# A change to a kernel

A Trainium2 kernel in Tile. Each change is traced through the code before it is run; then its result is given, and at the end why.

## The inputs

From the reference program:

~~~python
kernel_name = 'mk_conv_attn_hybrid_d2_conv_nchw256_68f6f3'
~~~

The reference program's inputs, by name, type and shape:

~~~text
x: float32 [2, 256, 64, 64]
L0_conv_W_in: float32 [256, 512]
L0_conv_conv_w: float32 [256, 4]
L0_conv_conv_b: float32 [256]
L0_conv_W_x: float32 [256, 48]
L0_conv_W_dt: float32 [16, 256]
L0_conv_b_dt: float32 [256]
L0_conv_A_log: float32 [256, 16]
L0_conv_D: float32 [256]
L0_conv_W_out: float32 [256, 256]
L1_attn_ln_gamma: float32 [256]
L1_attn_ln_beta: float32 [256]
L1_attn_f_in_proj_w: float32 [1024, 256]
L1_attn_f_conv_w: float32 [512, 1, 4]
L1_attn_f_conv_b: float32 [512]
L1_attn_f_x_proj_w: float32 [48, 512]
L1_attn_f_dt_proj_w: float32 [512, 16]
L1_attn_f_dt_proj_b: float32 [512]
L1_attn_f_A_log: float32 [512, 16]
L1_attn_f_D: float32 [512]
L1_attn_f_out_proj_w: float32 [256, 512]
L1_attn_b_in_proj_w: float32 [1024, 256]
L1_attn_b_conv_w: float32 [512, 1, 4]
L1_attn_b_conv_b: float32 [512]
L1_attn_b_x_proj_w: float32 [48, 512]
L1_attn_b_dt_proj_w: float32 [512, 16]
L1_attn_b_dt_proj_b: float32 [512]
L1_attn_b_A_log: float32 [512, 16]
L1_attn_b_D: float32 [512]
L1_attn_b_out_proj_w: float32 [256, 512]
L1_ffn_Wr: float32 [256, 8]
L1_ffn_br: float32 [8]
L1_ffn_W1: float32 [8, 256, 256]
L1_ffn_b1: float32 [8, 256]
L1_ffn_g1: float32 [8, 256]
L1_ffn_be1: float32 [8, 256]
L1_ffn_m1: float32 [8, 256]
L1_ffn_v1: float32 [8, 256]
L1_ffn_W2: float32 [8, 256, 256]
L1_ffn_b2: float32 [8, 256]
L1_ffn_g2: float32 [8, 256]
L1_ffn_be2: float32 [8, 256]
L1_ffn_m2: float32 [8, 256]
L1_ffn_v2: float32 [8, 256]
L1_ffn_Wo: float32 [8, 256, 256]
L1_ffn_bo: float32 [8, 256]
~~~

## The kernel

This version passes the check below. Parts that the changes do not touch are left out, as marked.

~~~python
from contextlib import ExitStack
import concourse.bass as bass
import concourse.tile as tile
from concourse import mybir
from concourse.masks import make_identity
from concourse._compat import with_exitstack
F32 = mybir.dt.float32
AF = mybir.ActivationFunctionType
ALU = mybir.AluOpType
AX = mybir.AxisListType
P = 128
NB, C, L = 2, 256, 4096
KC = C // P
T = 512
# ... lines 15 to 24 stand in the diff
M_B, M_G, M_BE, M_M, M_V = range(5)
class Scan:
    def __init__(self, params, w, din, batch, layer, flip):
        self.params, self.din, self.nj = params, din, din // P
        self.batch, self.layer, self.flip = batch, layer, flip
        self.w = w
    def cols(self, c):
        c = NCH - 1 - c if self.flip else c
        return slice(c * T, (c + 1) * T)
class Slots:
    def __init__(self):
        self.at = {}
    def put(self, slot, queue, fn):
        self.at.setdefault((slot, queue), []).append(fn)
    def run(self, slot, queue):
        for fn in self.at.pop((slot, queue), []):
            fn()
    def drain(self, upto):
        for slot in range(upto):
            for queue in ("sp", "pe", "act", "dve", "pool"):
                self.run(slot, queue)
@with_exitstack
def hybrid_kernel(ctx: ExitStack, tc: tile.TileContext, a: dict, out: bass.AP):
    nc = tc.nc
    PSUM = bass.MemoryType.PSUM
    DRAM = bass.MemoryType.DRAM
    const = ctx.enter_context(tc.tile_pool(name="const", bufs=1))
    drp = ctx.enter_context(tc.tile_pool(name="drp", bufs=1, space=DRAM))
    ident = const.tile([P, P], F32, name="ident")
    make_identity(nc, ident)
    mean_w = const.tile([P, P], F32, name="mean_w")
    nc.vector.memset(mean_w, 1.0 / C)
    one_col = const.tile([P, 1], F32, name="one_col")
    nc.vector.memset(one_col, 1.0)
    eps5 = const.tile([P, 1], F32, name="eps5")
    nc.vector.memset(eps5, 1e-5)
    eps10 = const.tile([P, 1], F32, name="eps10")
# ... lines 62 to 75 left out
    t_dram = [drp.tile([P, KC, L], F32, name=f"t_dram{b}") for b in range(NB)]
    n2_dram = [drp.tile([P, NCH, KC, T], F32, name=f"n2_dram{b}") for b in range(NB)]
    def rsqrt(dst, src, eps, scale=1.0):
        nc.scalar.activation(dst, src, AF.Ln, bias=eps, scale=scale)
        nc.scalar.activation(dst, dst, AF.Exp, scale=-0.5)
    def centred(pool, psp, x, tag):
        n = x.shape[2]
        ps = psp.tile([P, T], F32, tag="ps", name=f"mean_{tag}")
        for k in range(KC):
            nc.tensor.matmul(ps[:, :n], mean_w, x[:, k, :], start=(k == 0), stop=(k == KC - 1))
        cen = pool.tile([P, KC, T], F32, tag="cen", name=f"cen_{tag}")
        nc.vector.tensor_tensor(
            cen, x, ps.rearrange("p (o t) -> p o t", o=1).to_broadcast([P, KC, T]), ALU.subtract
        )
        sq = pool.tile([P, KC, T], F32, tag="sq", name=f"sq_{tag}")
        nc.scalar.activation(sq, cen, AF.Square)
        var = psp.tile([P, T], F32, tag="ps", name=f"var_{tag}")
        for k in range(KC):
            nc.tensor.matmul(var, mean_w, sq[:, k, :], start=(k == 0), stop=(k == KC - 1))
        return cen, sq, var
    def over_channels(t):
        return t.rearrange("p (o t) -> p o t", o=1).to_broadcast([P, KC, T])
    with ExitStack() as st:
        wp = st.enter_context(tc.tile_pool(name="wp", bufs=1))
        wk = st.enter_context(tc.tile_pool(name="wk", bufs=1))
# ... lines 101 to 113 stand in the diff
        g16 = const.tile([P, P // 8], F32, name="g16")
        nc.vector.tensor_reduce(g16, ident.rearrange("p (g k) -> p g k", k=8), AX.X, ALU.add)
        nc.vector.tensor_scalar(
            blk8, g16.rearrange("p (g o) -> p g o", o=1).to_broadcast([P, P // 8, 8]),
# ... lines 118 to 124 stand in the diff
                nc.sync.dma_start(vec, job.params["vec"])
                w["vec"] = vec
                w["in"] = wp.tile([P, KC, 2 * job.din], F32, tag="w_in", name=f"w_in_{tag}")
                nc.sync.dma_start(w["in"], job.params["W_in"].rearrange("(k p) n -> p k n", p=P))
                w["x"] = wp.tile([P, nj, P], F32, tag="w_x", name=f"w_x_{tag}")
# ... lines 130 to 139 stand in the diff
                w["a"] = wp.tile([P, nj, NS], F32, tag="w_a", name=f"w_a_{tag}", bufs=2)
# ... lines 141 to 157 stand in the diff
            st6 = wp.tile([P, KC, NCH, nc.vector.BN_STATS_DIM], F32, tag="st6", name=f"st6_{b}")
            return st6
        def group_norm(st6, jobs_of, tag):
            mv = wk.tile([P, KC, 2], F32, tag="mv", name=f"mv_{tag}")
            for k in range(KC):
                nc.vector.bn_aggr(mv[:, k, :], st6[:, k, :, :].rearrange("p c s -> p (c s)"))
            mean, var = mv[:, :, 0], mv[:, :, 1]
            ps = psp.tile([P, T], F32, tag="ps", name=f"gm_{tag}")
            nc.tensor.matmul(ps[:, :KC], blk8, mean, start=True, stop=True)
            dm = wk.tile([P, KC], F32, tag="dm", name=f"dm_{tag}")
            nc.vector.tensor_tensor(dm, mean, ps[:, :KC], ALU.subtract)
            nc.vector.tensor_tensor(dm, dm, dm, ALU.mult)
            nc.vector.tensor_tensor(dm, dm, var, ALU.add)
            nc.tensor.matmul(ps[:, KC : 2 * KC], blk8, dm, start=True, stop=True)
            gs = wp.tile([P, KC], F32, tag="gn_s", name=f"gn_s_{tag}", bufs=2)
            rsqrt(gs, ps[:, KC : 2 * KC], eps5)
            gb = wp.tile([P, KC], F32, tag="gn_b", name=f"gn_b_{tag}", bufs=2)
            nc.vector.scalar_tensor_tensor(gb, ps[:, :KC], -1.0, gs, ALU.mult, ALU.mult)
            jobs_of.gs, jobs_of.gb = gs, gb
        l0 = dict(W_in=a["l0_W_in"], W_x=a["l0_W_x"], W_dt=a["l0_W_dt"], W_out=a["l0_W_out"], vec=a["l0_vec"])
        lf, lb = (
            {k: a[f"{d}_{k}"] for k in ("W_in", "W_x", "W_dt", "W_out", "vec")} for d in "fb"
        )
        kinds = [(l0, {}, 256, 0, False), (lf, {}, 512, 1, False), (lb, {}, 512, 1, True)]
        jobs = [Scan(p, w, d, b, layer, flip) for p, w, d, layer, flip in kinds for b in range(NB)]
        steps = [(job, c) for job in jobs for c in range(NCH)]
        cks = [{} for _ in steps]
        tags = [f"{n}_{c}" for n in range(len(jobs)) for c in range(NCH)]
        def norm(i, s0, sl):
            (job, c), ck, tag = steps[i], cks[i], tags[i]
            s = job.cols(c)
            b = job.batch
            def alloc():
                ck["nx"] = wk.tile([P, KC, T], F32, tag="nx", name=f"nx_{tag}", bufs=2)
            if job.flip:
# ... lines 193 to 195 left out
                sl.put(s0, "sp", load)
                return
            def load_x():
                alloc()
                ck["x"] = wk.tile([P, KC, T], F32, tag="x", name=f"x_{tag}")
                src = t_dram[b] if job.layer else a["x"][b].rearrange("(k p) l -> p k l", p=P)
                nc.sync.dma_start(ck["x"], src[:, :, s])
            sl.put(max(s0 - 4, 0), "sp", load_x)
            if job.layer == 0:
                def scale():
                    for k in range(KC):
                        nc.scalar.activation(
                            ck["nx"][:, k, :], ck["x"][:, k, :], AF.Identity,
                            bias=job.gb[:, k : k + 1], scale=job.gs[:, k : k + 1],
                        )
                sl.put(s0, "act", scale)
                return
            def mean():
                ck["ps"] = psp.tile([P, T], F32, tag="ps", name=f"mean_{tag}")
# ... lines 215 to 218 left out
            def centre():
                ck["cen"] = wk.tile([P, KC, T], F32, tag="cen", name=f"cen_{tag}")
                nc.vector.tensor_tensor(ck["cen"], ck["x"], over_channels(ck["ps"]), ALU.subtract)
            def square():
                ck["n1"] = wk.tile([P, KC, T], F32, tag="n1", name=f"n1_{tag}")
# ... lines 224 to 230 left out
            def roots():
                ck["r1"] = psp.tile([P, T], F32, tag="ps", name=f"r1_{tag}")
                rsqrt(ck["r1"], ck["var"], eps5)
                rsqrt(ck["var"], ck["var"], eps10, scale=1.0 + 1e-5)
            def divide():
                nc.vector.tensor_tensor(ck["n1"], ck["cen"], over_channels(ck["r1"]), ALU.mult)
                nc.vector.tensor_tensor(ck["cen"], ck["cen"], over_channels(ck["var"]), ALU.mult)
            def add():
                nc.gpsimd.tensor_tensor(ck["x"], ck["x"], ck["n1"], ALU.add)
            def affine():
                for k in range(KC):
                    nc.scalar.activation(
                        ck["nx"][:, k, :], ck["cen"][:, k, :], AF.Identity,
                        bias=lngb[:, 1, k : k + 1], scale=lngb[:, 0, k : k + 1],
                    )
            def store():
                nc.sync.dma_start(n2_dram[b][:, c, :, :], ck["nx"])
                nc.sync.dma_start(t_dram[b][:, :, s], ck["x"])
            for d, queue, fn in (
                (0, "pe", mean), (1, "dve", centre), (2, "act", square), (3, "pe", variance),
                (4, "act", roots), (5, "dve", divide), (6, "pool", add), (6, "act", affine),
                (7, "sp", store),
            ):
                sl.put(s0 + d, queue, fn)
        def in_proj(job, ck, m, name):
            ps = psp.tile([P, T], F32, tag="ps", name=name)
            for k in range(KC):
                rhs = ck["nx"][:, k, ::-1] if job.flip else ck["nx"][:, k, :]
                nc.tensor.matmul(
                    ps, job.w["in"][:, k, m * P : (m + 1) * P], rhs,
# ... lines 261 to 270 stand in the diff
            def xs(j):
                ps = {}
                def pe():
                    ps[0] = in_proj(job, ck, j, f"xs_{tag}_{j}")
                def act():
                    if j == 0 and c:
                        nc.scalar.copy(job.xs[:, :, 0:3], job.xs[:, :, T : T + 3])
                    nc.scalar.copy(job.xs[:, j, 3:], ps[0])
                return pe, act, None
            def conv(j):
                v = {}
                def pe():
                    v["ps"] = psp.tile([P, T], F32, tag="ps", name=f"conv_{tag}_{j}")
                    for k in range(4):
                        nc.tensor.matmul(
                            v["ps"], w["conv"][:, j, k, :], job.xs[:, j, k : k + T],
                            start=(k == 0), stop=(k == 3),
                        )
                def act():
                    if j == 0:
                        nc.scalar.preload_act_table_set("exp_and_others")
                    v["th"] = wk.tile([P, T], F32, tag="th", name=f"thx_{tag}_{j}", bufs=3)
# ... lines 293 to 301 stand in the diff
                v = {}
                def pe():
# ... lines 304 to 310 stand in the diff
                    ck["dbc"] = wk.tile([P, T], F32, tag="dbc", name=f"dbc_{tag}")
                    nc.scalar.activation(ck["dbc"], v["ps"], AF.Identity, bias=one_row)
                    ck["bc"] = bcd.tile([2, NS, T], F32, tag="bc", name=f"bcd_{tag}")
                    nc.sync.dma_start(
                        ck["bc"].rearrange("h s t -> (h s) t"), ck["dbc"][DTR + 1 : DTR + 1 + 2 * NS, :]
                    )
                return pe, act, None
            def softplus(j):
                v = {}
                def pe():
                    v["ps"] = psp.tile([P, T], F32, tag="ps", name=f"dt_{tag}_{j}")
                    nc.tensor.matmul(
                        v["ps"], w["dt"][:, j * P : (j + 1) * P], ck["dbc"], start=True, stop=True
                    )
                def act():
                    if j == 0:
                        nc.scalar.preload_act_table_set("natural_log_exp_and_others")
                    v["th"] = wk.tile([P, T], F32, tag="th", name=f"sp_{tag}_{j}", bufs=3)
                    nc.scalar.activation(v["th"], v["ps"], AF.Abs)
# ... lines 330 to 340 stand in the diff
                    v["ps"] = in_proj(job, ck, nj + j, f"z_{tag}_{j}")
                def act():
                    if j == 0:
                        nc.scalar.preload_act_table_set("exp_and_others")
# ... lines 345 to 360 stand in the diff
                order = [f(j) for f in (xs, conv) for j in range(nj)]
            else:
                order = [xs(0), xs(1), conv(0), xs(2), conv(1), xs(3), conv(2), conv(3)]
            for n, fns in enumerate(order):
                put(s0 + n // rate, fns)
            s0 += len(order) // rate
            put(s0 + 2, x_proj())
            s0 += 4
            for j in range(nj):
                put(s0 + j // rate, softplus(j))
            s0 += nj // rate
            if i + 1 < len(steps):
                norm(i + 1, s0, sl)
                s0 += 6 if steps[i + 1][0].layer and not steps[i + 1][0].flip else 1
            for j in range(nj):
                put(s0 + j, gate(j))
            return s0 + nj + 2
        quads = [
# ... lines 379 to 474 stand in the diff
            v = {}
            def load():
                v["x"] = wk.tile([P, KC, T], F32, tag="xr", name=f"xr_{tag}")
                src = t_dram[b] if job.layer else a["x"][b].rearrange("(k p) l -> p k l", p=P)
                nc.sync.dma_start(v["x"], src[:, :, s])
            def project(m):
# ... lines 481 to 487 stand in the diff
                x = v["x"][:, m, :]
                x = x[:, ::-1] if job.flip else x
                nc.vector.tensor_tensor(x, v[m], x, ALU.add)
            sl.put(max(s0 - 3, 0), "sp", load)
            for m in range(KC):
                sl.put(s0 + m, "pe", lambda m=m: project(m))
                sl.put(s0 + m + 2, "dve", lambda m=m: add(m))
            sl.put(s0 + KC + 2, "sp", lambda: nc.sync.dma_start(t_dram[b][:, :, s], v["x"]))
        st6 = stats_of(0)
        for q in range(4):
            t = bqp.tile([P, KC, 2, T], F32, tag="bq", name=f"gx_{q}")
            nc.sync.dma_start(
                t, a["x"][0].rearrange("(k p) (q l) -> p q k l", p=P, q=4)[:, q].rearrange("p k (h t) -> p k h t", h=2)
            )
            for k in range(KC):
                for h in range(2):
                    nc.vector.bn_stats(st6[:, k, 2 * q + h, :], t[:, k, h, :])
        group_norm(st6, jobs[0], "0")
        sl = Slots()
        norm(0, 4, sl)
        sl.drain(20)
# ... lines 509 to 527 stand in the diff
                prepare(i + 1, 4 if wide else 0, sl, 1 if wide or steps[i + 1][0].nj == 2 else 2)
            if i < 4:
                def chunk_stats(k, c=c):
                    v = {}
                    def load():
                        v["x"] = wk.tile([P, KC, T], F32, tag="cen", name=f"xst_{c}_{k}")
                        nc.sync.dma_start(
                            v["x"],
                            a["x"][1].rearrange("(k p) l -> p k l", p=P)[:, :, (2 * c + k) * T : (2 * c + k + 1) * T],
                        )
                    def stat():
                        for kk in range(KC):
                            nc.vector.bn_stats(st6[:, kk, 2 * c + k, :], v["x"][:, kk, :])
                    return load, stat
                if i == 0:
                    st6 = stats_of(1)
                for k in range(2):
                    load, stat = chunk_stats(k)
                    sl.put(4 + 6 * k, "sp", load)
                    sl.put(7 + 6 * k, "dve", stat)
# ... lines 548 to 614 stand in the diff
    with ExitStack() as st:
        mw = st.enter_context(tc.tile_pool(name="mw", bufs=1))
        mk = st.enter_context(tc.tile_pool(name="mk", bufs=2))
        ps_o = st.enter_context(tc.tile_pool(name="ps_o", bufs=1, space=PSUM))
        psp = st.enter_context(tc.tile_pool(name="psm", bufs=4, space=PSUM))
        wr = mw.tile([P, KC, E], F32, name="wr")
        nc.sync.dma_start(wr, a["Wr"].rearrange("(k p) e -> p k e", p=P))
        br = mw.tile([1, E], F32, name="br")
        nc.sync.dma_start(br, a["br"])
        bn = mw.tile([P, 2, 5, E, KC], F32, name="bn")
        nc.sync.dma_start(bn, a["bn"])
        bo = mw.tile([E, C], F32, name="bo")
        nc.sync.dma_start(bo, a["bo"])
        we = {}
        for e in range(E):
            for name in ("W1", "W2", "Wo"):
                we[name, e] = mw.tile([P, KC, C], F32, name=f"{name}_{e}")
                nc.sync.dma_start(we[name, e], a[name][e].rearrange("(k p) n -> p k n", p=P))
        nc.vector.tensor_scalar(wr, wr, 1.0 / NB, None, ALU.mult)
        ones_row = mw.tile([1, P], F32, name="ones_row")
        nc.vector.memset(ones_row, 1.0)
        sel = mw.tile([E, E, P], F32, name="sel")
        nc.vector.tensor_copy(
            sel, ident[:E, :E].rearrange("p (e o) -> p e o", o=1).to_broadcast([E, E, P])
# ... lines 639 to 642 left out
        of = mw.tile([P, 2, E, KC], F32, name="of")
        rsqrt(sc, bn[:, :, M_V], eps3)
        nc.vector.tensor_tensor(sc, sc, bn[:, :, M_G], ALU.mult)
        nc.vector.tensor_tensor(of, bn[:, :, M_B], bn[:, :, M_M], ALU.subtract)
        nc.vector.tensor_tensor(of, of, sc, ALU.mult)
        nc.vector.tensor_tensor(of, of, bn[:, :, M_BE], ALU.add)
        def tokens(i):
            s = slice(i * T, (i + 1) * T)
            xs, ns = [], []
            for b in range(NB):
                x = mk.tile([P, KC, T], F32, tag="x", name=f"x_{i}{b}", bufs=4)
                nc.sync.dma_start(x, t_dram[b][:, :, s])
                cen, _, var = centred(mk, psp, x, f"m{i}{b}")
                r = mk.tile([P, T], F32, tag="r", name=f"r_{i}{b}")
                rsqrt(r, var, eps5)
                n = mk.tile([P, KC, T], F32, tag="n", name=f"n_{i}{b}", bufs=4)
                nc.vector.tensor_tensor(n, cen, over_channels(r), ALU.mult)
                xs.append(x)
                ns.append(n)
            return xs, ns
        def route(i, ns):
            q = T // P
            ps = psp.tile([P, q, E], F32, tag="ps", name=f"lg_{i}")
# ... lines 666 to 674 left out
            nc.vector.tensor_reduce(mx, ps, AX.X, ALU.max)
            w = mk.tile([P, q, E], F32, tag="w", name=f"w_{i}")
            wide = [P, q, E]
            nc.vector.tensor_tensor(
                w, ps, mx.rearrange("p (q o) -> p q o", o=1).to_broadcast(wide), ALU.subtract
            )
            nc.scalar.activation(w, w, AF.Exp)
            sm = mk.tile([P, q], F32, tag="sm", name=f"sm_{i}")
            nc.vector.tensor_reduce(sm, w, AX.X, ALU.add)
            nc.vector.reciprocal(sm, sm)
            nc.vector.tensor_tensor(
                w, w, sm.rearrange("p (q o) -> p q o", o=1).to_broadcast(wide), ALU.mult
            )
            pt = psp.tile([P, T], F32, tag="ps", name=f"wt_{i}")
            for t in range(q):
                nc.tensor.transpose(pt[:E, t * P : (t + 1) * P], w[:, t, :], ident)
            wt = mk.tile([E, T], F32, tag="wt", name=f"wts_{i}")
            nc.scalar.copy(wt, pt[:E, :])
            return wt
        def layer(x, w, l, e, tag):
            h = mk.tile([P, KC, T], F32, tag=f"h{l}", name=f"h{l}_{tag}")
            for m in range(KC):
                ps = psp.tile([P, T], F32, tag="ps", name=f"hp{l}_{tag}_{m}")
# ... lines 698 to 702 left out
                nc.scalar.activation(
                    h[:, m, :], ps, AF.Relu,
                    bias=of[:, l, e, m : m + 1], scale=sc[:, l, e, m : m + 1],
# ... lines 706 to 711 left out
        for i in range(NCH):
# ... lines 713 to 719 left out
            for e in range(E):
                wps = psp.tile([P, T], F32, tag="ps", name=f"wb_{i}_{e}")
                nc.tensor.matmul(wps, sel[:, e, :], wt, start=True, stop=True)
                wb = mk.tile([P, T], F32, tag="wb", name=f"wbs_{i}_{e}")
                nc.vector.tensor_copy(wb, wps)
                h1 = [layer(ns[b], we["W1", e], 0, e, f"{i}_{e}_{b}") for b in range(NB)]
                h2 = [layer(h1[b], we["W2", e], 1, e, f"{i}_{e}_{b}") for b in range(NB)]
                for b in range(NB):
                    nc.vector.tensor_tensor(h2[b], h2[b], over_channels(wb), ALU.mult)
                    for m in range(KC):
                        for k in range(KC):
                            nc.tensor.matmul(
                                y[:, b, m, :], we["Wo", e][:, k, m * P : (m + 1) * P], h2[b][:, k, :],
                                start=False, stop=(e == E - 1 and k == KC - 1),
                            )
                if e == E // 2 and i + 1 < NCH:
                    ready = prepare(i + 1)
            for b in range(NB):
                o = mk.tile([P, KC, T], F32, tag="o", name=f"o_{i}{b}")
                nc.vector.tensor_tensor(o, y[:, b], xs[b], ALU.add)
                nc.sync.dma_start(
                    out[b].rearrange("(k p) l -> p k l", p=P)[:, :, i * T : (i + 1) * T], o
                )
def kernel(**inputs):
    import numpy as np
    import concourse.bacc as bacc
    from concourse.bass_utils import run_bass_kernel_spmd
    g = {k: np.asarray(v) for k, v in inputs.items()}
    def parts(v):
# ... lines 749 to 756 stand in the diff
        o[:, DTR + 1 : DTR + 1 + 2 * NS] = w[:, DTR:]
        return o
    def dt_rows(w, b):
        o = np.zeros((P, w.shape[1]), w.dtype)
        o[:DTR] = w
# ... lines 762 to 791 stand in the diff
    )
    ffn = {k[7:]: v for k, v in g.items() if k.startswith("L1_ffn_")}
    for k in ("Wr", "W1", "W2", "Wo", "bo"):
        arrays[k] = ffn[k]
    arrays["br"] = ffn["br"].reshape(1, E)
    bn = np.stack([np.stack([ffn[f"{n}{l}"] for n in ("b", "g", "be", "m", "v")]) for l in (1, 2)])
    arrays["bn"] = bn.reshape(2, 5, E, KC, P).transpose(4, 0, 1, 2, 3)
    arrays = {f"in_{k}": np.ascontiguousarray(v) for k, v in arrays.items()}
    nc = bacc.Bacc("TRN2", target_bir_lowering=False, num_devices=1)
    aps = {
        k[3:]: nc.dram_tensor(k, v.shape, mybir.dt.from_np(v.dtype), kind="ExternalInput").ap()
        for k, v in arrays.items()
    }
    out = nc.dram_tensor("out_0", (NB, C, L), F32, kind="ExternalOutput").ap()
    with tile.TileContext(nc) as tc:
        hybrid_kernel(tc, aps, out)
    r = run_bass_kernel_spmd(nc, [arrays], core_ids=[0])
    return r.results[0]["out_0"].reshape(g["x"].shape)
~~~

## The check

Each version is built for the chip and then run in the instruction-level simulator with its race detector on. The run must end, and the outputs must be finite and agree with the reference within bounds. A version can fail by a data race, a semaphore race, a deadlock, NaN or inf, wrong values, a read of memory that it has not written, or a refusal by the build. The simulator fills memory that was never written with NaN and refuses most reads of bytes that still belong to an earlier tile. Tile gives a tile its slot at its first write; tiles of one tag take their slots in the order in which the code first writes them, while other ready work may be reordered; a deadlock over slots is found when the kernel is built. The race detector takes semaphore waits and drains, with what follows from them, as order. Queue order serves between TensorE's matmuls and transposes, except in the row-tile case below; on another engine it does not order a compute instruction's write after an earlier compute instruction's read, whatever the distance. It also counts as data races, when nothing orders them, two engines on one PSUM bank and 32-partition quadrant, reads included; two matmuls from different row tiles of one tiling mode into one bank and quadrant; and two Pool instructions in which different Q7 cores both read or both write the same 16 partitions, the cores being counted from each operand's start partition. A wait on an engine's compute instruction covers its earlier compute instructions. Most reads of SBUF or PSUM bytes last written under another tensor's name are refused, padding included.

## Change 1, to the kernel above

~~~diff
--- before.py
+++ after.py
@@ -15,10 +15,12 @@
 NCH = L // T
 NS = 16
 DTR = 16
-QN = NS // 2
-TILES = [(r, col, (col - r) % 2) for r, col in ((0, 0), (1, 1), (0, 1), (1, 0))]
+QN = 8
+SG = 4
+CG = P // SG
 POOL_C = {0: 2, 2: 4, 3: 5, 5: 7}
 POOL_AT = {0: "b3", 1: "c0 b4 b5", 3: "c2 b6", 4: "c3 b7", 6: "c5 b8 b9", 7: "b10"}
+POOL_AT_2 = {**POOL_AT, 6: "c5 b8", 7: "b9 b10"}
 E = 8
 V_CW, V_CB, V_DB, V_D, V_A = 0, 4, 5, 6, 7
 NV = V_A + NS
@@ -101,13 +103,17 @@
         bcp = st.enter_context(tc.tile_pool(name="bcp", bufs=4))
         bcd = st.enter_context(tc.tile_pool(name="bcd", bufs=2, space=DRAM))
         bqp = st.enter_context(tc.tile_pool(name="bqp", bufs=6))
-        ps_y = st.enter_context(tc.tile_pool(name="ps_y", bufs=1, space=PSUM))
+        ps_y = st.enter_context(tc.tile_pool(name="ps_y", bufs=2, space=PSUM))
         ps_d = st.enter_context(tc.tile_pool(name="ps_d", bufs=2, space=PSUM))
         psp = st.enter_context(tc.tile_pool(name="psp", bufs=2, space=PSUM))
         lngb = const.tile([P, 2, KC], F32, name="lngb")
         nc.sync.dma_start(lngb, a["ln_gb"])
         one_row = const.tile([P, 1], F32, name="one_row")
         nc.sync.dma_start(one_row, a["one_row"])
+        stack = const.tile([P, CG], F32, name="stack")
+        nc.vector.tensor_reduce(
+            stack, ident.rearrange("p (s c) -> p c s", s=SG), AX.X, ALU.add
+        )
         half = const.tile([P, P], F32, name="half")
         nc.vector.tensor_scalar(half, ident, 0.5, None, ALU.mult)
         blk8 = const.tile([P, P // 8, 8], F32, name="blk8")
@@ -118,7 +124,7 @@
             1.0 / 8, None, ALU.mult,
         )
         blk8 = blk8.rearrange("p g k -> p (g k)")
-        def load_weights(job, tag, sl):
+        def load_weights(job, tag, sl, last_skip):
             nj, w = job.nj, job.w
             def load():
                 vec = wp.tile([P, nj, NV], F32, tag="vec", name=f"vec_{tag}", bufs=2)
@@ -130,10 +136,6 @@
                 nc.sync.dma_start(w["x"], job.params["W_x"].rearrange("(j p) n -> p j n", p=P))
                 w["dt"] = wp.tile([P, job.din], F32, tag="w_dt", name=f"w_dt_{tag}")
                 nc.sync.dma_start(w["dt"], job.params["W_dt"])
-                w["out"] = wp.tile([P, nj, C], F32, tag="w_out", name=f"w_out_{tag}", bufs=2)
-                nc.sync.dma_start(
-                    w["out"], job.params["W_out"].rearrange("(j p) n -> p j n", p=P)
-                )
             def small():
                 w["cb"] = wp.tile([P, nj], F32, tag="w_cb", name=f"w_cb_{tag}", bufs=2)
                 nc.scalar.mul(w["cb"], w["vec"][:, :, V_CB], 0.5)
@@ -141,17 +143,23 @@
                 nc.scalar.activation(w["a"], w["vec"][:, :, V_A:], AF.Exp)
                 nc.scalar.mul(w["a"], w["a"], -1.0)
                 w["conv"] = wp.tile([P, nj, 4, P], F32, tag="w_conv", name=f"w_conv_{tag}")
-                w["d"] = wp.tile([P, nj, P], F32, tag="w_d", name=f"w_d_{tag}", bufs=2)
             def diagonals(j):
                 for k in range(4):
                     nc.scalar.mul(w["conv"][:, j, k, :], half, w["vec"][:, j, V_CW + k : V_CW + k + 1])
-                nc.scalar.mul(w["d"][:, j, :], ident, w["vec"][:, j, V_D : V_D + 1])
+            def skips():
+                w["d"] = wp.tile([P, nj, P], F32, tag="w_d", name=f"w_d_{tag}")
+                for j in range(nj):
+                    nc.scalar.mul(w["d"][:, j, :], ident, w["vec"][:, j, V_D : V_D + 1])
             sl.put(0, "sp", load)
             sl.put(1, "act", small)
             for j in range(nj):
                 sl.put(1 + j, "act", lambda j=j: diagonals(j))
+            sl.put(last_skip + 1, "act", skips)
+        def load_out(job, tag):
+            w = job.w["out"] = wp.tile([P, job.nj, C], F32, tag="w_out", name=f"w_out_{tag}")
+            nc.sync.dma_start(w, job.params["W_out"].rearrange("(j p) n -> p j n", p=P))
         def start_job(job, tag):
-            job.h = wp.tile([P, NS, job.nj], F32, tag="h_state", name=f"h_state_{tag}", bufs=2)
+            job.h = wp.tile([P, job.nj, SG, SG], F32, tag="h_state", name=f"h_state_{tag}", bufs=2)
             job.xs = wk.tile([P, job.nj, T + 3], F32, tag="xs", name=f"xs_{tag}")
             nc.vector.memset(job.xs[:, :, 0:3], 0.0)
         def stats_of(b):
@@ -261,10 +269,6 @@
                     start=(k == 0), stop=(k == KC - 1),
                 )
             return ps
-        def pair_tile(ck, key, j, tag, bufs):
-            if j % 2 == 0:
-                ck[key, j // 2] = wk.tile([P, 2, T], F32, tag=key, name=f"{key}_{tag}_{j}", bufs=bufs)
-            return ck[key, j // 2][:, j % 2, :]
         def prepare(i, s0, sl, rate=1):
             (job, c), ck, tag = steps[i], cks[i], tags[i]
             nj, w = job.nj, job.w
@@ -293,9 +297,9 @@
                     nc.scalar.activation(v["th"], v["ps"], AF.Tanh, bias=w["cb"][:, j : j + 1])
                     nc.scalar.activation(v["th"], v["th"], AF.Identity, bias=one_col)
                 def dve():
-                    xc = pair_tile(ck, "xc", j, tag, 3)
+                    ck["xc", j] = wk.tile([P, T], F32, tag="xc", name=f"xc_{tag}_{j}", bufs=6)
                     nc.vector.scalar_tensor_tensor(
-                        xc, v["ps"], w["cb"][:, j : j + 1], v["th"], ALU.add, ALU.mult
+                        ck["xc", j], v["ps"], w["cb"][:, j : j + 1], v["th"], ALU.add, ALU.mult
                     )
                 return pe, act, dve
             def x_proj():
@@ -304,7 +308,7 @@
                     v["ps"] = psp.tile([P, T], F32, tag="ps", name=f"dbc_{tag}")
                     for j in range(nj):
                         nc.tensor.matmul(
-                            v["ps"], w["x"][:, j, :], ck["xc", j // 2][:, j % 2, :],
+                            v["ps"], w["x"][:, j, :], ck["xc", j],
                             start=(j == 0), stop=(j == nj - 1),
                         )
                 def act():
@@ -330,11 +334,17 @@
                     nc.scalar.activation(v["th"], v["th"], AF.Exp, scale=-1.0)
                     nc.scalar.activation(v["th"], v["th"], AF.Ln, bias=one_col)
                 def dve():
-                    dt = pair_tile(ck, "dt", j, tag, 3)
-                    nc.vector.scalar_tensor_tensor(dt, v["ps"], 0.0, v["th"], ALU.max, ALU.add)
-                    if j % 2:
-                        ck["dt_done", j // 2] = True
-                return pe, act, dve
+                    v["dt"] = wk.tile([P, T], F32, tag="dt", name=f"dt_{tag}_{j}", bufs=2)
+                    nc.vector.scalar_tensor_tensor(v["dt"], v["ps"], 0.0, v["th"], ALU.max, ALU.add)
+                def pool():
+                    v["xdt"] = wk.tile([P, T], F32, tag="xdt", name=f"xdt_{tag}_{j}", bufs=2)
+                    nc.gpsimd.tensor_tensor(v["xdt"], v["dt"], ck["xc", j], ALU.mult)
+                def store(key):
+                    d = ck["rep", key, j] = bcd.tile(
+                        [P, T], F32, tag=f"{key}{j}", name=f"{key}d_{tag}_{j}"
+                    )
+                    nc.sync.dma_start(d, v[key])
+                return pe, act, dve, pool, lambda: store("dt"), lambda: store("xdt")
             def gate(j):
                 v = {}
                 def pe():
@@ -345,16 +355,19 @@
                     v["th"] = wk.tile([P, T], F32, tag="th", name=f"thz_{tag}_{j}", bufs=3)
                     nc.scalar.activation(v["th"], v["ps"], AF.Tanh, scale=0.5)
                 def dve():
-                    sz = pair_tile(ck, "sz", j, tag, 4)
-                    nc.vector.scalar_tensor_tensor(sz, v["th"], 1.0, v["ps"], ALU.add, ALU.mult)
+                    ck["sz", j] = wk.tile([P, T], F32, tag="sz", name=f"sz_{tag}_{j}", bufs=8)
+                    nc.vector.scalar_tensor_tensor(
+                        ck["sz", j], v["th"], 1.0, v["ps"], ALU.add, ALU.mult
+                    )
                 return pe, act, dve
             def put(s, fns):
-                for d, queue, fn in zip(range(3), ("pe", "act", "dve"), fns):
+                queues = ((0, "pe"), (1, "act"), (2, "dve"), (2, "pool"), (3, "sp"), (4, "sp"))
+                for (d, queue), fn in zip(queues, fns):
                     if fn is not None:
                         sl.put(s + d, queue, fn)
             if c == 0:
                 if "in" not in w:
-                    load_weights(job, tag, sl)
+                    load_weights(job, tag, sl, 8 * steps[i - 1][0].nj - 7 if i else 4)
                     s0 = max(s0, 4)
                 sl.put(s0, "act", lambda: start_job(job, tag))
             if nj == 2 or rate == 2:
@@ -379,96 +392,103 @@
             (i, jp, n) for i, (job, _) in enumerate(steps) for jp in range(job.nj // 2) for n in range(QN)
         ]
         nq = len(quads)
-        bq, bt, ct, da, y = {}, {}, {}, {}, {}
-        loads, wanted = ([], []), []
-        def load_bc(g, h, store):
-            i, _, n = quads[g]
-            t = bcp.tile([P, 2, T], F32, tag=f"bc{h}", name=f"bc{h}_{g}")
-            nc.sync.dma_start(t, cks[i]["bc"][h, 2 * n : 2 * n + 2, :].partition_broadcast(P))
-            store[g] = t
-        def want(h, *gs):
-            loads[h].extend(g for g in gs if g < nq)
-        def flush():
-            for h in range(2):
-                while loads[h] and "bc" in cks[quads[loads[h][0]][0]]:
-                    load_bc(loads[h].pop(0), h, ct if h else bt)
+        bq, da, y = {}, {}, {}
+        pending, wanted = [], []
+        def at(g):
+            i, jp, n = quads[g]
+            return i, 2 * jp + n // SG, n % SG
+        def load_states(i, h, sg):
+            t = bcp.tile([P, T], F32, tag=f"bc{h}", name=f"bc{h}_{tags[i]}_{sg}", bufs=5)
+            src = cks[i]["bc"][h, sg * SG : (sg + 1) * SG, :]
+            nc.sync.dma_start(
+                t, src.rearrange("s (o t) -> s o t", o=1).to_broadcast([SG, CG, T])
+            )
+            cks[i]["bc", h, sg] = t
+        def load_rep(i, key, j):
+            t = wk.tile([P, SG, T], F32, tag=f"r{key}", name=f"r{key}_{tags[i]}_{j}", bufs=2)
+            src = cks[i]["rep", key, j].rearrange("(q c) t -> c q t", q=SG)
+            for s in range(SG):
+                nc.sync.dma_start(t[s * CG : (s + 1) * CG], src)
+            cks[i]["r" + key, j] = t
+        def load_later(i, slot):
+            nj = steps[i][0].nj
+            for sg, (b, c) in enumerate(((-16, -16), (-13, -6), (-12, -1), (-9, 0))):
+                pending.append((slot + b, ("bc",), lambda sg=sg: load_states(i, 0, sg), i))
+                pending.append((slot + c, ("bc",), lambda sg=sg: load_states(i, 1, sg), i))
+            for j in range(nj):
+                for key, off in (("xdt", (-8, -4)[j % 2]), ("dt", -4)):
+                    pending.append(
+                        (slot + 8 * j + off, ("rep", key, j), lambda j=j, key=key: load_rep(i, key, j), i)
+                    )
+            pending.sort(key=lambda p: p[0])
+        def flush(slot):
+            for p in list(pending):
+                if p[0] <= slot and (p[1] if len(p[1]) > 1 else p[1][0]) in cks[p[3]]:
+                    pending.remove(p)
+                    p[2]()
         def want_b(*gs):
             wanted.extend(g for g in gs if g < nq)
-            while wanted and wanted[0] in bt and ("dt_done", quads[wanted[0]][1]) in cks[quads[wanted[0]][0]]:
+            while wanted:
+                i, j, sg = at(wanted[0])
+                if ("bc", 0, sg) not in cks[i] or ("rxdt", j) not in cks[i]:
+                    break
                 emit_b(wanted.pop(0))
+        def over_groups(t):
+            return t.rearrange("p (o t) -> p o t", o=1).to_broadcast([P, SG, T])
         def emit_b(g):
-            i, jp, n = quads[g]
+            i, j, sg = at(g)
             ck = cks[i]
-            if n == 0:
-                ck["xdt", jp] = wk.tile([P, 2, T], F32, tag="xdt", name=f"xdt_{g}", bufs=2)
-                nc.gpsimd.tensor_tensor(ck["xdt", jp], ck["dt", jp], ck["xc", jp], ALU.mult)
-            bq[g] = bqp.tile([P, 2, 2, T], F32, tag="bq", name=f"bq_{g}")
-            nc.gpsimd.tensor_tensor(
-                bq[g],
-                ck["xdt", jp].rearrange("p (o j) t -> p o j t", o=1).to_broadcast([P, 2, 2, T]),
-                bt.pop(g).rearrange("p s (o t) -> p s o t", o=1).to_broadcast([P, 2, 2, T]),
-                ALU.mult,
+            bq[g] = bqp.tile([P, SG, T], F32, tag="bq", name=f"bq_{g}")
+            nc.gpsimd.tensor_tensor(bq[g], ck["rxdt", j], over_groups(ck["bc", 0, sg]), ALU.mult)
+        def emit_decay(g, h):
+            if g >= nq or ("rdt", at(g)[1]) not in cks[at(g)[0]]:
+                return
+            i, j, sg = at(g)
+            da[g, h] = ps_d.tile([P, 2, T], F32, tag="da", name=f"da_{g}_{h}")
+            for k in range(2):
+                q = 2 * h + k
+                nc.scalar.activation(
+                    da[g, h][:, k, :], cks[i]["rdt", j][:, q, :], AF.Exp,
+                    scale=steps[i][0].w["a"][:, j, q * SG + sg : q * SG + sg + 1],
+                )
+        def emit_scan(g, h, k):
+            i, j, sg = at(g)
+            job, c = steps[i]
+            d, q = da[g, h], 2 * h + k
+            b = bq[g][:, q, :]
+            nc.vector.tensor_tensor_scan(
+                b if quads[g][2] in POOL_C else d[:, k, :], d[:, k, :], b,
+                job.h[:, j, sg, q : q + 1] if c else 0.0, ALU.mult, ALU.add,
             )
-        def emit_decay(g, s):
-            if g >= nq or ("dt_done", quads[g][1]) not in cks[quads[g][0]]:
-                return
-            i, jp, n = quads[g]
-            da[g, s] = ps_d.tile([P, 2, T], F32, tag="da", name=f"da_{g}_{s}")
-            for j in range(2):
-                nc.scalar.activation(
-                    da[g, s][:, j, :], cks[i]["dt", jp][:, j, :], AF.Exp,
-                    scale=steps[i][0].w["a"][:, 2 * jp + j, 2 * n + s : 2 * n + s + 1],
+        def emit_times_c(g, h):
+            i, j, sg = at(g)
+            d, two = da.pop((g, h)), slice(2 * h, 2 * h + 2)
+            nc.vector.tensor_tensor(
+                bq[g][:, two, :], d,
+                cks[i]["bc", 1, sg].rearrange("p (o t) -> p o t", o=1).to_broadcast([P, 2, T]), ALU.mult,
+            )
+            nc.vector.tensor_copy(steps[i][0].h[:, j, sg, two], d[:, :, T - 1])
+        def emit_carry(g):
+            i, j, sg = at(g)
+            nc.scalar.copy(steps[i][0].h[:, j, sg, :], bq[g][:, :, T - 1])
+        def emit_times_c_quad(g):
+            i, j, sg = at(g)
+            nc.gpsimd.tensor_tensor(bq[g], bq[g], over_groups(cks[i]["bc", 1, sg]), ALU.mult)
+        def emit_sum(g):
+            i, j, sg = at(g)
+            for q in range(SG):
+                nc.tensor.matmul(
+                    y[i, j][q * CG : (q + 1) * CG, :], stack, bq[g][:, q, :],
+                    start=False, stop=(sg == SG - 1),
                 )
-        def emit_scan(g, s, j):
-            i, jp, n = quads[g]
-            job, c = steps[i]
-            d = da[g, s]
-            b = bq[g][:, s, j, :]
-            nc.vector.tensor_tensor_scan(
-                b if n in POOL_C else d[:, j, :], d[:, j, :], b,
-                job.h[:, 2 * n + s, 2 * jp + j : 2 * jp + j + 1] if c else 0.0,
-                ALU.mult, ALU.add,
+        def emit_skip(i, j):
+            y[i, j] = ps_y.tile([P, T], F32, tag="y", name=f"y_{i}_{j}")
+            nc.tensor.matmul(
+                y[i, j], steps[i][0].w["d"][:, j, :], cks[i]["xc", j], start=True, stop=False
             )
-        def emit_times_c(g, s):
-            i, jp, n = quads[g]
-            job, _ = steps[i]
-            d = da.pop((g, s))
-            nc.vector.tensor_tensor(
-                bq[g][:, s, :, :], d, ct[g][:, s : s + 1, :].to_broadcast([P, 2, T]), ALU.mult
-            )
-            nc.vector.tensor_copy(job.h[:, 2 * n + s, 2 * jp : 2 * jp + 2], d[:, :, T - 1])
-        def emit_carry(g):
-            i, jp, n = quads[g]
-            job, _ = steps[i]
-            nc.scalar.copy(
-                job.h[:, 2 * n : 2 * n + 2, 2 * jp : 2 * jp + 2], bq[g][:, :, :, T - 1]
-            )
-        def emit_times_c_quad(g):
-            nc.gpsimd.tensor_tensor(
-                bq[g], bq[g],
-                ct[g].rearrange("p s (o t) -> p s o t", o=1).to_broadcast([P, 2, 2, T]), ALU.mult,
-            )
-        def emit_sum(g, ss):
-            i, jp, n = quads[g]
-            for s in ss:
-                for r, col, j in TILES:
-                    rows, out_ = slice(64 * r, 64 * r + 64), slice(64 * col, 64 * col + 64)
-                    nc.tensor.matmul(
-                        y[i, jp][out_, r, :], ident[rows, rows], bq[g][rows, s, j, :],
-                        start=False, stop=(n == QN - 1 and s == 1),
-                    )
-        def emit_skip(i, jp):
-            job, _ = steps[i]
-            y[i, jp] = ps_y.tile([P, 2, T], F32, tag="y", name=f"y_{i}_{jp}")
-            for r, col, j in TILES:
-                rows, out_ = slice(64 * r, 64 * r + 64), slice(64 * col, 64 * col + 64)
-                nc.tensor.matmul(
-                    y[i, jp][out_, r, :], job.w["d"][rows, 2 * jp + j, rows],
-                    cks[i]["xc", jp][rows, j, :], start=True, stop=False,
-                )
-        def emit_gate(i, jp):
-            sz = cks[i]["sz", jp]
-            nc.vector.scalar_tensor_tensor(sz, y.pop((i, jp)), 0.5, sz, ALU.mult, ALU.mult)
+        def emit_gate(i, j):
+            sz = cks[i]["sz", j]
+            nc.vector.scalar_tensor_tensor(sz, y.pop((i, j)), 0.5, sz, ALU.mult, ALU.mult)
         def finish(i, s0, sl):
             (job, c), ck, tag = steps[i], cks[i], tags[i]
             s, b = job.cols(c), job.batch
@@ -481,7 +501,7 @@
                 v[m] = psp.tile([P, T], F32, tag="ps", name=f"o_{tag}_{m}")
                 for j in range(job.nj):
                     nc.tensor.matmul(
-                        v[m], job.w["out"][:, j, m * P : (m + 1) * P], ck["sz", j // 2][:, j % 2, :],
+                        v[m], job.w["out"][:, j, m * P : (m + 1) * P], ck["sz", j],
                         start=(j == 0), stop=(j == job.nj - 1),
                     )
             def add(m):
@@ -509,19 +529,20 @@
         sl = Slots()
         end = prepare(0, 0, sl)
         sl.drain(end + 8)
-        want(0, 0, 1, 2)
-        want(1, 0, 1)
-        want(0, 3, 4, 5)
-        flush()
+        load_later(0, 0)
+        flush(0)
         want_b(0, 1, 2)
         emit_decay(0, 0)
         in_order()
-        last = None
+        done = []
         st6 = None
         for i, (job, c) in enumerate(steps):
             sl = Slots()
             np_ = job.nj // 2
             wide = job.nj == 4
+            if job.w.get("out_of") is not job.params:
+                job.w["out_of"] = job.params
+                sl.put(8, "sp", lambda job=job, tag=tags[i]: load_out(job, tag))
             if i:
                 finish(i - 1, 3 if wide else 5, sl)
             if i + 1 < len(steps):
@@ -548,67 +569,60 @@
             if i == 5:
                 sl.put(15, "dve", lambda: group_norm(st6, jobs[1], "1"))
             g0 = quads.index((i, 0, 0))
+            if i + 1 < len(steps):
+                load_later(i + 1, 2 * g0 + 2 * QN * np_)
             for q in range(np_ * QN):
                 g = g0 + q
                 _, jp, n = quads[g]
-                for s in range(2):
-                    slot = 2 * q + s
+                for h in range(2):
+                    slot = 2 * q + h
                     first = slot % (2 * QN)
                     sl.run(slot, "sp")
-                    flush()
-                    if first == 2 and last is not None:
-                        emit_gate(*last)
-                        last = None
-                    if first == 3:
-                        emit_skip(i, jp)
+                    flush(2 * g0 + slot)
+                    if first in (2, 12) and done:
+                        emit_gate(*done.pop(0))
+                    if first in (1, 9):
+                        emit_skip(i, 2 * jp + first // 8)
                     sl.run(slot, "pe")
-                    if s == 0:
+                    if h == 0:
                         if g and (n - 1) % QN not in POOL_C:
-                            emit_sum(g - 1, (1,))
+                            emit_sum(g - 1)
                         for m, due in POOL_C.items():
                             if due == n:
-                                emit_sum(g - n + m, (0, 1))
-                    elif n not in POOL_C:
-                        emit_sum(g, (0,))
-                    if first == 0 and g:
-                        pi, pjp, _ = quads[g - 1]
-                        last = (pi, pjp)
-                    if s == 0 and n - 1 in POOL_C:
+                                emit_sum(g - n + m)
+                        if n in (0, 5) and g:
+                            done.append(at(g - 1 - n % 4)[:2])
+                    if h == 0 and n - 1 in POOL_C:
                         emit_carry(g - 1)
-                    if s == 0:
+                    if h == 0:
                         emit_decay(g, 1)
                     else:
                         emit_decay(g + 1, 0)
                     sl.run(slot, "act")
-                    if s == 0:
-                        for what in POOL_AT.get(n, "").split():
+                    emit_scan(g, h, 0)
+                    sl.run(slot, "dve")
+                    emit_scan(g, h, 1)
+                    if n not in POOL_C:
+                        emit_times_c(g, h)
+                    if h == 0:
+                        for what in (POOL_AT if wide else POOL_AT_2).get(n, "").split():
                             m = g - n + int(what[1:])
                             if what[0] == "c":
                                 emit_times_c_quad(m)
                             else:
-                                want(0, m + 3)
-                                flush()
                                 want_b(m)
-                    else:
-                        want(1, g + 2)
-                        flush()
                     sl.run(slot, "pool")
-                    emit_scan(g, s, 0)
-                    sl.run(slot, "dve")
-                    emit_scan(g, s, 1)
-                    if n not in POOL_C:
-                        emit_times_c(g, s)
             in_order()
-            if sl.at:
+            if sl.at or wanted:
                 sl.drain(64)
-                flush()
+                flush(2 * g + 2)
                 want_b()
                 if (g + 1, 0) not in da:
                     emit_decay(g + 1, 0)
         g = nq - 1
-        emit_sum(g, (1,))
+        emit_sum(g)
         i = len(steps) - 1
-        emit_gate(i, steps[i][0].nj // 2 - 1)
+        emit_gate(i, steps[i][0].nj - 1)
         sl = Slots()
         finish(i, 0, sl)
         sl.drain(10)
@@ -749,8 +763,10 @@
         v = v.reshape(-1, P, *v.shape[1:])
         return np.ascontiguousarray(np.swapaxes(v, 0, 1))
     def vec(conv_w, conv_b, dt_b, D, A_log):
-        cols = [conv_w.reshape(-1, 4), conv_b[:, None], dt_b[:, None], D[:, None], A_log]
-        return parts(np.concatenate(cols, axis=1))
+        cols = [conv_w.reshape(-1, 4), conv_b[:, None], dt_b[:, None], D[:, None]]
+        nj = A_log.shape[0] // P
+        decay = A_log.reshape(nj, SG, CG, NS // SG, SG).transpose(4, 2, 0, 1, 3).reshape(P, nj, NS)
+        return np.concatenate([parts(np.concatenate(cols, axis=1)), decay], axis=2)
     def x_cols(w):
         o = np.zeros((w.shape[0], P), w.dtype)
         o[:, :DTR] = w[:, :DTR]
@@ -762,30 +778,20 @@
         o[DTR] = b
         return o
     arrays = {"x": g["x"].reshape(NB, C, L)}
-    def summed(din):
-        o = np.empty(din, np.int64)
-        for jp in range(din // (2 * P)):
-            for r, col, j in TILES:
-                at, of = (2 * jp + r) * P + 64 * col, (2 * jp + j) * P + 64 * r
-                o[at : at + 64] = np.arange(of, of + 64)
-        return o
-    def z_last(w):
-        din = w.shape[1] // 2
-        return np.concatenate([w[:, :din], w[:, din:][:, summed(din)]], axis=1)
     arrays["one_row"] = np.zeros((P, 1), np.float32)
     arrays["one_row"][DTR] = 1.0
     l0 = {k[8:]: v for k, v in g.items() if k.startswith("L0_conv_")}
-    arrays["l0_W_in"] = z_last(l0["W_in"])
-    arrays["l0_W_out"] = l0["W_out"][summed(l0["W_out"].shape[0])]
+    arrays["l0_W_in"] = l0["W_in"]
+    arrays["l0_W_out"] = l0["W_out"]
     arrays["l0_W_x"] = x_cols(l0["W_x"])
     arrays["l0_W_dt"] = dt_rows(l0["W_dt"], l0["b_dt"])
     arrays["l0_vec"] = vec(l0["conv_w"], l0["conv_b"], l0["b_dt"], l0["D"], l0["A_log"])
     for d in "fb":
         l1 = {k[10:]: v for k, v in g.items() if k.startswith(f"L1_attn_{d}_")}
-        arrays[f"{d}_W_in"] = z_last(l1["in_proj_w"].T)
+        arrays[f"{d}_W_in"] = l1["in_proj_w"].T
         arrays[f"{d}_W_x"] = x_cols(l1["x_proj_w"].T)
         arrays[f"{d}_W_dt"] = dt_rows(l1["dt_proj_w"].T, l1["dt_proj_b"])
-        arrays[f"{d}_W_out"] = l1["out_proj_w"].T[summed(l1["out_proj_w"].shape[1])]
+        arrays[f"{d}_W_out"] = l1["out_proj_w"].T
         arrays[f"{d}_vec"] = vec(l1["conv_w"], l1["conv_b"], l1["dt_proj_b"], l1["D"], l1["A_log"])
     arrays["ln_gb"] = np.stack(
         [parts(g["L1_attn_ln_gamma"]), parts(g["L1_attn_ln_beta"])], axis=1
~~~

### Trace

1. Hunks in order.
 - Constants: QN=8, SG=4, CG=32; POOL_AT_2 added, TILES removed.
 - Pools: `ps_y` bufs 1→2 (tile becomes [P,T]); `stack` [128,32] added.
 - Weights: `w_out` and `w_d` go to one buffer, written by `load_out` and `skips`; `h_state` is [P,nj,4,4].
 - `xc`, `sz`, `dt`, `xdt` become single [P,T] tiles (bufs 6, 8, 2, 2); DRAM tags `dt{j}`, `xdt{j}` added.
 - `put` gains pool and two sp entries.
 - Scan core: partition = state s × channel c, free axis q; tags `rdt`, `rxdt` (bufs 2), `bc0`, `bc1` (bufs 5); `pending` and `flush`.
 - Main loop: new times for sums, skips and gates.
 - Host: the decay columns of `vec` are permuted, `summed` and `z_last` dropped.

2. Layout. `load_rep` fills `t[s * CG : (s + 1) * CG]` from `"(q c) t -> c q t"`, so partition 32s+c, column q holds channel 32q+c. `load_states` broadcasts [4,32,T], so partition 32s+c holds state 4sg+s. Host decay: `.transpose(4, 2, 0, 1, 3)` gives (s,c,j,q,sg), hence column 4q+sg, and the exponent reads `q * SG + sg`. `stack[p,c]` sums `ident[p, 32s+c]` over s, so it is 1 where p mod 32 = c. Output rows `q * CG` then hold channel 32q+c in natural order, which fits unpermuted W_in and W_out.

3. Does the four-quadrant accumulation keep its partial sums? `emit_skip` is one 128×128 matmul with `start=True`, whose zero region on the Trainium skill's PSUM page is the bank times all written quadrants. The sums use `start=False` with K=128, writing 32 partitions at 0/32/64/96. There are no different row tiles, and column tiles touch different quadrants. Skip slots are 1 and 9; the first sums are at slot 4 (n=2) for even j and slot 10 (n=5) for odd j. Each skip precedes its sums.

4. Sum completion. Even j: n=0 and 1 at n=2, n=2 at n=4, n=3 at n=5. Odd j: n=4 at 5, n=5 and 6 at 7, n=7 at the next n=0. `at(g - 1 - n % 4)` at n=5 is g-2, n=3, even j; at n=0 it is g-1, odd j. Gates run at slots 12 and 2. The even y is freed at 12, before the next even skip at 17; the odd y at the next 2, before 9. Two y buffers suffice. The last odd j is summed and gated after the loop.

5. PSUM: y 2 banks, da 2×2 = 4, ps 2; total 8, which fits exactly.

6. SBUF, in bytes from printed tiles at nj=4.
 - const: about 2400.
 - wp: vec 768, in 8192, x 2048, dt 2048, out 4096, cb 64, a 512, conv 8192, d 2048, h 512, st6 384, gn 128 = 28992.
 - wk: nx 8192, x/cen/n1 12288, xs 8256, th 6144, dbc 2048, xr 4096, xc 12288, dt and xdt 8192, rdt and rxdt 32768, sz 16384, small 64 = 110720.
 - bcp 20480, bqp 49152.
 The total is 211744. The skill's usable figure, 224 − 16, is about 208 KiB. About 1.2 KB remain; left-out lines 62 to 75 could add small constants.

7. Do the replicas exist when Python asks for them? Wide step: prepare starts at 4, x_proj act at 15, softplus at 16..19, dt stores 19..22, xdt stores 20..23. Loads are due at 16 (bc), 24 (xdt 0) and 28 (dt 0). Narrow step: x_proj act at 7, softplus at 8 and 9, stores 11..13; rxdt 0 loads at 12, where sp and `flush` precede `b8`. The first wide job, prepared in the last narrow step, shifts by 4: dt 0 is stored at 15, xdt 0 at 16. `flush` at 15 gives rdt for `emit_decay(g + 1, 0)`; the end-of-step `drain`, `flush` and `want_b()` emit the waiting products before the next scan. No missing key appears.

8. Is b4 late? It is wanted at slot 2 but rxdt of odd j loads at slot 4, so it is emitted at slot 6 with b5 and b6; its scan is at slot 8. In time.

9. Slot cycle on `bc0`? The next step's sg1 load falls at -13, while the reader of the old sg0, b4, is emitted at -10 and needs rxdt loaded at -12 on the same sync queue. The sg1 load must wait for b4. The rxdt load has another tag, and its slot waits only on an older product, b3 of the previous j. Other ready work may be reordered, so the rxdt load can go ahead; no true dependency cycle remains. bc1 loads at -16, -6, -1, 0 follow their old readers at -7, -4, -3.

10. `xdt` bufs=2 at rate 2 (last narrow step): softplus at 12,12,13,13, so xdt 2 is written at 15 while the stores of xdt 0 and 1 come at 16. The write waits for those stores, which need only xdt 0 and 1; no cycle. dt stores at 15 precede the dve at 15.

11. Other rotations. rxdt j=2 loads at +8, after b3 at 0; rdt j=2 at +12, after the last decay of j=0 at slot 6. xc 6: conv 2 and 3 write at 12 and 13, after skips at 1 and 9. bq 6: at n=3 tiles 2..6 are live, tiles 0 and 1 freed at n=2. sz 8: step i-1 is read by `finish` at 3 or 5 before new gates.

12. Single `w_out`: `load_out` at slot 8 follows the previous job's projection at 3..6, and first use is in the next step. Single `w_d`: last skip at 9 or 25, `skips` at 10 or 26, next use at slot 1 of the new job. The dictionary `{}` is shared by both batches, so `out_of` matches.

13. Carry and state. `emit_carry` for n=0,2,3,5 runs at n+1, before `c0`, `c2`, `c3`, `c5` later in the same iteration, so the copy sees the scan, not its product. DVE scans use `job.h[:, j, sg, q]` only when c>0, written in the previous step.

14. Engine legality. Pool operands of this change are dt, xc, xdt, rxdt, bc and bq, all SBUF, all from partition 0. Times-C has one PSUM input. The scan keeps its earlier operand kinds. `load_states` pairs a [128,512] destination with a [4,32,512] source of equal count; whether the builder demands equal shapes is not shown, and the Trainium skill does not say.

15. Weighing. No fault is certain on any schedule. The tightest items are the 1.2 KB of SBUF and the shape pairing in `load_states`. The riskiest access is the early bc0 load, closed by the rxdt load depending on no later tile of that tag. The forecast is a pass, with a build refusal the main alternative.

Verdict before the run: it passes the check (chance of passing: 75 in 100).

### Result

The version deadlocked.

~~~text
DeadlockException: Deadlock detected!
Tile bc0_2_1_1_5460 (needed by I-5461, InstDMACopy from kernel.py::403) is waiting for a slot of tag 'bc0' of pool 'bcp' (bufs=5); all of that tag's slots are held by bc0_2_0_0_4967, bc0_2_0_1_4971, bc0_2_0_2_4973, bc0_2_0_3_4975, bc0_2_1_0_5407.
Tile xdt_2_1_2_5517 (needed by I-5518, InstTensorTensor from kernel.py::341) is waiting for a slot of tag 'xdt' of pool 'wk' (bufs=2); all of that tag's slots are held by xdt_2_1_0_5456, xdt_2_1_1_5477.
Tile dt_2_1_3_5527 (needed by I-5528, InstTensorScalarPtr from kernel.py::338) is waiting for a slot of tag 'dt' of pool 'wk' (bufs=2); all of that tag's slots are held by dt_2_1_1_5472, dt_2_1_2_5514.
If the tiles on a line above must be live at the same time, raise bufs= for their tag or give some of them another tag.
  line 812, in kernel: with tile.TileContext(nc) as tc:
~~~

## Trying a fix

In the wide step 2_0, the sync DMA I-5461 for bc0_2_1_1 is emitted at slot 32 - 13 = 19. It needs the slot of bc0_2_0_0, whose last reader is b4 of j=3. That product needs rxdt 3, loaded on sync at slot 20, so `want_b` emits it at 22. Sync stalls, and the stores at 19 and 20 behind it hold the two slots each of xdt and dt. xdt_2_1_2 then blocks Pool and dt_2_1_3 blocks DVE. Step 9 dismissed this cycle by trusting reordering. The offsets -13 and -12 in `load_later` set it off. The sg1 load must follow b4 and the sg2 load b5, both at -10, yet the loads must precede their readers at -4 and -2. Offset -9, which sg3 already has, does both without another buffer.

~~~diff
--- before.py
+++ after.py
@@ -413,5 +413,5 @@
         def load_later(i, slot):
             nj = steps[i][0].nj
-            for sg, (b, c) in enumerate(((-16, -16), (-13, -6), (-12, -1), (-9, 0))):
+            for sg, (b, c) in enumerate(((-16, -16), (-9, -6), (-9, -1), (-9, 0))):
                 pending.append((slot + b, ("bc",), lambda sg=sg: load_states(i, 0, sg), i))
                 pending.append((slot + c, ("bc",), lambda sg=sg: load_states(i, 1, sg), i))
~~~

In a wide step the sg1 and sg2 bc0 loads move to slot 23, where sg3's already is, after the readers of old states 0, 1 and 2 at 22, so each slot wait points back in program order. Narrow steps load at slot 8 or later anyway. Recounted releases of bc1, rdt, rxdt, bq, xc and y also precede their reuse. No space is added. Remaining risks are the tight SBUF total and a race or wrong value that the build failure hid. Chance of passing: 77 in 100.

The patched version passed the check.

The run confirms that the later offsets remove the deadlock and that the check finds no second fault behind it; the patched version was not run on a chip. The patch cures the fault. It gives up lead: the sg1 and sg2 loads fall due four and three slots later. Another place is the offset -4 of the odd xdt loads. "the stores at 19 and 20 behind it" is wrong: slot 19's runs before `flush`; those behind are at 20 and 21.

## Why change 1 failed

The rule comes from the check's text and the message: one tag's tiles take slots in code order, and a slot stays held until its last reader; here a sync DMA stuck on its slot was not passed by later ones. Before the change `emit_b` read `dt` and `xc` in SBUF and made `xdt` on Pool. No replica load stood between a `bc0` tile and its last reader.

On a chip. The build stops while the instructions are being ordered, so no program exists and nothing reaches a chip.

The trace in hindsight. Step 9 had the facts: the sg1 load at -13, the rxdt load at -12 "on the same sync queue", the old reader at -10. It then closed with "Other ready work may be reordered, so the rxdt load can go ahead", assuming without a check that a later sync DMA would be let past one stuck on a slot. `in_order()` fixes each engine's order here, so a later sync DMA could not go past it. Its "b3 of the previous j" is wrong too, though harmless: with two buffers rxdt 3 takes the slot of rxdt 1, whose last reader is b7 at slot 8.

Step 8 asked whether b4 was late only for its scan, "In time", not for the slot it holds in `bc0`. Step 10 counted only what the stores read, not the sync queue they share, but it speaks of the last narrow step, which the build got past; its "no cycle" is not refuted there. The trace never made that check for wide steps. Step 15 reused step 9's reason as the ground for a pass.

Ordinary narrow steps escape because "bc" is stored only at slot 7, so the sg1 load runs at slot 8, after b4 at 6. Wide steps have "bc" at slot 15, before the load is due at 19, and so get no such delay. The patched version gives them one by moving the sg1 and sg2 loads to slot 23, after b4, b5 and b6 at 22.

To carry over. When prefetch offsets are set by hand and the order on the queue is fixed, as `in_order()` fixes it here, list each rotating tag's new load beside the last reader of the tile it displaces; if that reader needs, directly or through other instructions, a DMA issued later on the same queue, treat it as a deadlock and do not rely on reordering.
